# A change to a kernel

A Trainium2 kernel in raw Bass. Each change is traced through the code before it is run; then its result is given, and at the end why.

## The inputs

The reference program's inputs, by name, type and shape:

~~~text
L0_attn_u: float32 [4, 1024, 256]
L0_attn_in_w: float32 [256, 768]
L0_attn_in_b: float32 [768]
L0_attn_short_w: float32 [768, 3]
L0_attn_short_b: float32 [768]
L0_attn_mlp_w1: float32 [3, 64]
L0_attn_mlp_b1: float32 [64]
L0_attn_mlp_w2: float32 [64, 64]
L0_attn_mlp_b2: float32 [64]
L0_attn_mlp_w3: float32 [64, 64]
L0_attn_mlp_b3: float32 [64]
L0_attn_mlp_wo: float32 [64, 256]
L0_attn_freq: float32 [1, 64]
L0_attn_filt_bias: float32 [256]
L0_attn_out_w: float32 [256, 256]
L0_attn_out_b: float32 [256]
L0_ffn_w1: float32 [1024, 256]
L0_ffn_b1: float32 [1024]
L0_ffn_w2: float32 [256, 1024]
L0_ffn_b2: float32 [256]
L0_c: float32 [4, 256]
L0_wmod: float32 [256, 1536]
L1_attn_Wq: float32 [256, 1024]
L1_attn_Wk: float32 [256, 256]
L1_attn_Wv: float32 [256, 256]
L1_attn_Wo: float32 [1024, 256]
L1_ffn_Wr: float32 [256, 8]
L1_ffn_br: float32 [8]
L1_ffn_W1: float32 [8, 256, 256]
L1_ffn_b1: float32 [8, 256]
L1_ffn_W2: float32 [8, 256, 256]
L1_ffn_b2: float32 [8, 256]
L1_c: float32 [4, 256]
L1_wmod: float32 [256, 1536]
~~~

## The kernel

This version passes the check below. Parts that the changes do not touch are left out, as marked.

~~~python
from contextlib import ExitStack
import numpy as np
import concourse.bass as bass
from concourse import mybir
F32 = mybir.dt.float32
F32R = mybir.dt.float32r
U32 = mybir.dt.uint32
ALU = mybir.AluOpType
ACT = mybir.ActivationFunctionType
AX = mybir.AxisListType.X
P = 128
B, L, D = 4, 1024, 256
NT = L // P
ND = D // P
HALF = 512
NHALF = L // HALF
EPS = 1e-5
S = 256
NB = L // S
ST = S // P
FILT = 64
EMB = 3
INNER = 3 * D
FFN_TURN = 5
FFN_LOW = 4
HID = 1024
NH1 = HID // P
HEADS, KV, HD = 16, 4, 64
GQ = HEADS // KV
QCOL, KCOL, VCOL = 0, HEADS * HD, (HEADS + KV) * HD
QKV = (HEADS + 2 * KV) * HD
TURNS = 4 + 2 * (KV - 1)
SCALE = HD ** -0.5
MASKED = -1e30
QRING = 2
PRING = 8
EXPERTS, TOPK = 8, 2
E_ORDER = (4, 2, 5, 3, 0, 1)
PAIRS = ((0, 1), (1, 1), (0, 2), (1, 2), (0, 0), (0, 3), (1, 3), (2, 2), (2, 3), (3, 3))
POOL_PAIRS = ((1, 1), (1, 2), (1, 3), (2, 2))
DVE_PAIRS = tuple(p for p in PAIRS if p not in POOL_PAIRS)
LN_FFN, LN_ATT, LN_MOE, LN_NEXT = range(4)
NLOADED = 16
PI_DOWN = 3.1415925
TWO_PI_HI = 6.28125
TWO_PI_LO = float(2 * np.pi - 6.28125)
ROUND = float(1.5 * 2 ** 23)
def shape_constants():
# ... lines 49 to 66 left out
    rope = np.tile(np.stack([cos.T, sin.T], axis=1), (P // (HD // 2), 1, 1))
    c = lambda a: np.ascontiguousarray(a, dtype=np.float32)
    return {"fwd": c(fwd), "inv": c(inv), "zT": c(z.T), "decay": c(decay), "rope": c(rope)}
def adaln_hyena_binffn_gqa_moe(nc, d, out, gate_scratch, kf_scratch, q_scratch, k_scratch, scratch):
    es = ExitStack()
    with es:
        def sb(name, shape, dt=F32, stack=es):
            return stack.enter_context(nc.sbuf_tensor(name, shape, dt))
        def sem(name):
            return es.enter_context(nc.semaphore(name))
# ... lines 77 to 99 left out
        escale = sb("escale", [P, 2, D])
# ... lines 101 to 103 left out
        var = sb("var", [P, NT])
        rstd = sb("rstd", [P, NT])
        hT = sb("hT", [P, 2, ND, L], F32R)
        hfull = sb("hfull", [P, 2, HALF])
        hrow = sb("hrow", [P, NT, D])
        tmp = sb("tmp", [P, 2, 2, D])
        zT = tmp[0:EMB, :, :, :].rearrange("p a b n -> p (a b n)")
        gabs, gsgn = hfull[0:B, 0, :], hfull[0:B, 1, :]
        with ExitStack() as a:
# ... lines 113 to 149 left out
        with ExitStack() as a:
            with ExitStack() as a3:
# ... lines 152 to 155 left out
                k2 = sb("k2", [HD + 1, 2, L], F32R, a3)
                v1 = sb("v1", [P, KV, NT, HD + 1], F32, a3)
                pT = sb("pT", [P, PRING, HALF], F32, a3)
                split = sb("split", [P, 2, 2, HALF], F32R, a3)
                orow = sb("orow", [P, NT, P], F32, a3)
                mx = sb("mx", [P, 2, NT], F32, a3)
                nm = sb("nm", [P, 2, NT], F32, a3)
                nmr = sb("nmr", [NT, 2, P], F32R, a3)
                den = sb("den", [P, 2, 4], F32, a3)
        with ExitStack() as a:
# ... lines 166 to 177 left out
            topi = sb("topi", [1, 8], U32, a)
        def turned(k):
            n = k if k < 4 else 2 + k % 2
            return oT[:, 2 * n:2 * n + 2, :].rearrange("p a n -> p (a n)").rearrange("p (k n) -> p k n", n=HALF)
        def split_of(k):
            if k in (2,) or k >= 4:
                return split[:, :, :, :]
            at = 4 * (k % 3)
            return pT[:, at:at + 4, :].bitcast(F32R).rearrange("p (a e) n -> p a e n", a=2)
        ps = es.enter_context(nc.psum_tensor("ps", [P, 8, HALF], F32))
        bar = sem("bar")
        go = {e: sem("go_" + e) for e in ("tensor", "vector", "scalar", "gpsimd")}
        weights_stored = sem("weights_stored")
        stored = sem("stored")
        names = ["loaded", "loaded_filter", "loaded_c", "loaded_windows", "const_made", "filter_angle",
                 "filter_sine", "kern_done", "kf_done", "abs_done", "silu_done", "gate_rows", "gate_stored",
                 "mod_picked", "x_loaded", "x_next_loaded", "gates_loaded", "gates_mixed", "var_done",
                 "rstd_done", "hrow_done", "hT_done", "bias_added", "tap_made", "tap_done", "edge_done", "conv_done", "vx_done",
                 "vrow_done", "prod_done", "y_dve", "y_pool", "yv_done", "gelu_done", "g_lo_done", "h_lo_done",
                 "w1_split", "sgn_done", "raw_used", "loaded_raw", "l0_loaded", "rope_a", "rope_done", "rope_hi", "rope_lo",
                 "rope_stored0", "rope_stored1", "first_loaded", "q_loaded0", "q_loaded1", "k_loaded0", "k_loaded1",
                 "v_done", "nm_done", "nmr_done", "m_loaded0", "m_loaded1",
                 "exp_done", "masked_done", "o_done", "oT_done", "top_done", "w1_loaded0", "w1_loaded1",
                 "expert_loaded0", "expert_loaded1", "egelu_done", "x_done"]
        s = {}
# ... lines 203 to 209 left out
        def m_loaded(u):
            return s[f"m_loaded{u % QRING}"], 16 * (u // QRING + 1)
        def q_loaded(u):
            return s[f"q_loaded{u % QRING}"], 48 * (u // QRING + 1)
        def k_loaded(g):
            return s[f"k_loaded{g % 2}"], 48 * (g // 2 + 1)
        def rope_stored(k):
            return s[f"rope_stored{k % 2}"], 16 * (k // 2 + 1)
        class Banks:
            def __init__(self):
                self.reset()
            def reset(self):
                self.at, self.uses, self.frees, self.owner, self.chunk = 0, [0] * 8, [0] * 8, [None] * 8, {}
            def take(self, pe, key, n=1, until=None, at=None):
                if at is None:
                    while self.at % n:
# ... lines 226 to 241 left out
            def wait(self, eng, key):
                b, use = self.chunk[key]
                eng.wait_ge(ready[b], use)
                return b
        banks = {"setup": Banks(), "batch": Banks()}
        def part_ends(eng, name):
            eng.drain().then_inc(bar, 1)
            eng.wait_ge(go[name], 1)
            eng.sem_clear(go[name])
        def tapped(e):
            return {0: x0[:, e % ND, :], 1: x1[:, :], 2: vx[:, e % ND, :]}[e // ND]
        block = es.enter_context(nc.Block())
        @block.tensor
        def _(pe):
            mm, tr = nc.tensor.matmul, nc.tensor.transpose
            def split_mm(o, lhs, rhs, tiles):
                pairs = [(a, c, q) for q in range(tiles) for a, c in ((0, 0), (0, 1), (1, 0))]
                for n, (a, c, q) in enumerate(pairs):
                    i = mm(o, lhs(a, q), rhs(c, q), start=n == 0, stop=n == len(pairs) - 1)
                return i
            def sign_mm(o, lhs, rhs, pairs):
                for n, (a, q) in enumerate(pairs):
                    i = mm(o, lhs(a, q), rhs(a, q), start=n == 0, stop=n == len(pairs) - 1)
                return i
# ... lines 266 to 322 left out
            def normed(k, h):
                for dt in range(ND):
                    b = bk.take(pe, ("ln", k, h, dt), until=(s["hT_done"], (k * NHALF + h) * ND + dt + 1))
                    for u in range(4):
                        t = 4 * h + u
                        if dt == 0:
                            pe.wait_ge(s["hrow_done"], k * NT + t + 1)
                        i = tr(ps[:, b, u * P:(u + 1) * P], hrow[:, t, dt * P:(dt + 1) * P], ident[:, :])
                    i.then_inc(ready[b], 1)
# ... lines 332 to 335 left out
            def h_ready(k, h):
                pe.wait_ge(s["h_lo_done"], (k * NHALF + h + 1) * ND)
            def project(k, col):
                for e in range(2):
                    b = bk.take(pe, ("rope", k, e), until=(s["rope_a"], 2 * k + e + 1))
                    h, c = k % 2 if k >= 4 else k // 2, col + e * P
                    split_mm(ps[:, b, :], lambda a, q: wqkv[:, a, q, c:c + P],
                             lambda a, q: hT[:, a, q, h * HALF:(h + 1) * HALF], ND).then_inc(ready[b], 1)
            def project_values(h):
                for t in range(4 * h, 4 * h + 4, 2):
                    b = bk.take(pe, ("v", t), until=(s["v_done"], t // 2 + 1))
                    for u in range(2):
                        i = split_mm(ps[:, b, u * KV * HD:(u + 1) * KV * HD],
                                     lambda a, q: hT[:, a, q, (t + u) * P:(t + u + 1) * P],
                                     lambda a, q: wqkv[:, a, q, VCOL:QKV], ND)
                    i.then_inc(ready[b], 1)
            def score_rows(u, i):
                g, r, n = u // GQ, u % QRING, (i + 1) * P
                b = bk.take(pe, ("rows", u, i), 1 if n <= HALF else 2)
                if u == 0 and i == 0:
                    pe.wait_ge(s["first_loaded"], 16 * 6)
                elif i == (0 if u else 4):
                    pe.wait_ge(*q_loaded(u))
                    if u % GQ == 0:
                        pe.wait_ge(*k_loaded(g))
                for c in range(0, n, HALF):
                    e = min(n, c + HALF)
                    q = mm(ps[:, b + c // HALF, 0:e - c], qhh[:, r, i * P:(i + 1) * P], khl[:, g % 2, c:e],
                           start=True, stop=True)
                q.then_inc(ready[b], 1)
            def turn_maxima(u):
                b = bk.take(pe, ("nm", u), until=(s["nmr_done"], u + 1))
                pe.wait_ge(s["nm_done"], u + 1)
                tr(ps[0:NT, b, 0:P], nm[:, u % 2, :], ident[:, :]).then_inc(ready[b], 1)
            def score_cols(u, c, j):
                g, r = u // GQ, u % QRING
                lo, hi = max(c * HALF, j * P), (c + 1) * HALF
                b = bk.take(pe, ("cols", u, c, j), until=(s["exp_done"], 12 * u + 4 * c + j + 1))
                if c == 0 and j == 0:
                    pe.wait_ge(*m_loaded(u))
                mm(ps[:, b, 0:hi - lo], khl[:, g % 2, j * P:(j + 1) * P], qhh[:, r, lo:hi], start=True, stop=False)
                mm(ps[:, b, 0:hi - lo], k2[:, g % 2, j * P:(j + 1) * P], q2[:, r, lo:hi], start=False, stop=True)\
                    .then_inc(ready[b], 1)
            def values(u, c, i, b):
                g = u // GQ
                if i == 0 and u == 0:
                    pe.wait_ge(s["v_done"], NT // 2)
                pe.wait_ge(s["masked_done"], NT * u + i + 1)
                for j in range(i + 1):
                    lo = max(c * HALF, j * P)
                    slot = (12 * u + 4 * c + j) % PRING
                    q = mm(ps[:, b, (i % 4) * (HD + 1):(i % 4 + 1) * (HD + 1)],
                           pT[:, slot, i * P - lo:(i + 1) * P - lo], v1[:, g, j, :],
                           start=j == 0, stop=j == i)
                return q
            def turn_outputs(w):
                for h in range(NHALF):
                    b = bk.take(pe, ("o", w, h), until=(s["oT_done"], NHALF * w + h + 1))
                    pe.wait_ge(s["o_done"], 4 * w + 2 + h + 1)
                    for u in range(4):
                        i = tr(ps[:, b, u * P:(u + 1) * P], orow[:, 4 * h + u, :], ident[:, :])
                    i.then_inc(ready[b], 1)
            def gated_rows(dt):
                pe.wait_ge(s["vx_done"], dt + 1)
                for h in range(NHALF):
                    b = bk.take(pe, ("vrow", dt, h), until=(s["vrow_done"], dt * NHALF + h + 1), at=2 * dt + h)
                    for u in range(4):
                        i = tr(ps[:, b, u * P:(u + 1) * P], vx[:, dt, (4 * h + u) * P:(4 * h + u + 1) * P],
                               ident[:, :])
                    i.then_inc(ready[b], 1)
            def up_rows(n, e):
                for h in range(NHALF):
                    b = bk.take(pe, ("up", n, h), until=(s["conv_done"], n + 1), at=(2 * n + 4 * (n // 4)) % 8 + h)
                    split_mm(ps[:, b, :], lambda a, q: in_w[:, a, q, e * P:(e + 1) * P],
                             lambda a, q: hT[:, a, q, h * HALF:(h + 1) * HALF], ND).then_inc(ready[b], 1)
            def spectra(j):
                pe.wait_ge(s["vrow_done"], NHALF * (ND - 1) + j // 2 + 1)
                b = bk.take(pe, ("vf", j), 2, at=2 * j)
                for c in range(2):
                    for f in range(ST):
                        for q in range(ST):
                            i = mm(ps[:, b + c, f * D:(f + 1) * D], fwd[:, q, (ST * c + f) * P:(ST * c + f + 1) * P],
                                   vrow[:, ST * j + q, :], start=q == 0, stop=q == ST - 1)
                i.then_inc(ready[b], 1)
            def inverse(ip):
                pe.wait_ge(s["y_dve"], DVE_PAIRS.index((3, 3) if ip else (0, 0)) + 1)
                pe.wait_ge(s["y_pool"], POOL_PAIRS.index((2, 2) if ip else (1, 1)) + 1)
                for dt in range(ND):
                    b = bk.take(pe, ("y", ip, dt))
                    for u in range(2):
                        blk = 2 * ip + u
                        for q in range(2 * ST):
                            i = mm(ps[:, b, u * S:(u + 1) * S], Yf[:, blk, q // ST, q % ST, dt * P:(dt + 1) * P],
                                   inv[:, q, :], start=q == 0, stop=q == 2 * ST - 1)
                    i.then_inc(ready[b], 1)
            def long_out(h):
                pe.wait_ge(s["yv_done"], ND * (h + 1))
                for t in range(4 * h, 4 * h + 4, 2):
                    b = bk.take(pe, ("out0", t))
                    for u in range(2):
                        for q in range(ND):
                            i = mm(ps[:, b, u * D:(u + 1) * D], x0[:, q, (t + u) * P:(t + u + 1) * P], out_w[:, q, :],
                                   start=q == 0, stop=q == ND - 1)
                    i.then_inc(ready[b], 1)
            def route():
                h_ready(LN_MOE, 0)
                b = bk.take(pe, ("router",))
                split_mm(ps[0:1, b, 0:EXPERTS], lambda a, q: hT[:, a, q, 0:1], lambda a, q: wr[:, a, q, :], ND)\
                    .then_inc(ready[b], 1)
            with pe.Fori(0, B):
# ... lines 446 to 467 left out
                for t in range(0, NT, 2):
                    b = bk.take(pe, ("ffn2", t))
                    for u in range(2):
                        if u == 0 and t % 4 == 0:
                            pe.wait_ge(s["g_lo_done"], NH1 * (t // 4 + 1))
                        i = sign_mm(ps[:, b, u * D:(u + 1) * D],
                                    lambda a, q: gT[:, a, q, (t + u) * P:(t + u + 1) * P],
                                    lambda a, q: sgn2[:, q, :], [(a, q) for q in range(NH1) for a in range(2)])
                    i.then_inc(ready[b], 1)
                normed(LN_ATT, 0)
                h_ready(LN_ATT, 0)
                project(0, KCOL)
                project(1, QCOL)
                normed(LN_ATT, 1)
                project_values(0)
                h_ready(LN_ATT, 1)
                project(2, KCOL)
                project(3, QCOL)
                project_values(1)
                for i in range(NT):
                    score_rows(0, i)
                turn_maxima(0)
# ... lines 490 to 556 left out
        def _(act):
            A = nc.scalar.activation
# ... lines 559 to 565 left out
            A(sgn1[:, :, :], x[:, :, :].rearrange("p t n -> p (t n)").rearrange("p (q n) -> p q n", q=ND), ACT.Sign)\
                .then_inc(s["sgn_done"], 1)
            A(sgn2[:, :, :], w2T[:, :, :], ACT.Sign).then_inc(s["sgn_done"], 1)
            act.drain()
            A(w2T[:, :, :], w2T[:, :, :], ACT.Abs).then_inc(s["abs_done"], 1)
# ... lines 571 to 577 left out
            A(alpha2[:, :], ps[:, b, 0:D], ACT.Copy, scale=1.0 / HID).then_inc(freed[b], 1)
            def normed(k, h, mod):
                for dt in range(ND):
                    n = (k * NHALF + h) * ND + dt
                    b = bk.wait(act, ("ln", k, h, dt))
                    if n >= 2:
                        act.wait_ge(s["h_lo_done"], n - 1)
                    args = {"bias": mod[:, 0, dt:dt + 1], "scale": mod[:, 1, dt:dt + 1]}
                    A(hfull[:, n % 2, :], ps[:, b, :], ACT.Identity, **args)
                    A(hT[:, 0, dt, h * HALF:(h + 1) * HALF], ps[:, b, :], ACT.Identity, **args)\
                        .then_inc(s["hT_done"], 1)
# ... lines 589 to 591 left out
            part_ends(act, "scalar")
            bk = banks["batch"]
            def high(k):
                act.wait_ge(s["rope_done"], k + 1)
                if k >= 3:
                    act.wait_ge(*rope_stored({3: 0, 4: 2}.get(k, k - 1)))
                A(split_of(k)[:, 0], turned(k)[:, 0:2, :], ACT.Copy).then_inc(s["rope_hi"], 1)
            def turn_maxima(u):
                b = bk.wait(act, ("nm", u))
                if u >= 2:
                    act.wait_ge(*m_loaded(u - 2))
                A(nmr[:, u % 2, :], ps[0:NT, b, 0:P], ACT.Copy).then_inc(s["nmr_done"], 1)
            def exps(u, c, j):
                n = 12 * u + 4 * c + j
                lo = max(c * HALF, j * P)
                b = bk.wait(act, ("cols", u, c, j))
                if (c, j) == (0, 0) and u:
                    bk.wait(act, ("pv", u - 1, 1))
                if (c, j) == (1, PRING - 4):
                    bk.wait(act, ("pv", u, 0))
                A(pT[:, n % PRING, 0:(c + 1) * HALF - lo], ps[:, b, 0:(c + 1) * HALF - lo], ACT.Exp, scale=SCALE)\
                    .then_inc(s["exp_done"], 1)
            def value_rows(h):
                for t in range(4 * h, 4 * h + 4, 2):
                    b = bk.wait(act, ("v", t))
                    A(v1[:, :, t:t + 2, 0:HD].rearrange("p g t n -> p t g n"),
                      ps[:, b, :].rearrange("p (t g n) -> p t g n", t=2, g=KV), ACT.Copy).then_inc(s["v_done"], 1)
            def turn_outputs(w):
                act.wait_ge(s["rope_lo"], 4 if w < 4 else TURNS)
                for h in range(NHALF):
                    b = bk.wait(act, ("o", w, h))
                    A(oT[:, w, h * HALF:(h + 1) * HALF], ps[:, b, :], ACT.Copy).then_inc(s["oT_done"], 1)
            def gated_rows(dt):
                for h in range(NHALF):
                    b = bk.wait(act, ("vrow", dt, h))
                    A(vrow[:, 4 * h:4 * h + 4, dt * P:(dt + 1) * P],
                      ps[:, b, :].rearrange("p (t n) -> p t n", t=4), ACT.Copy).then_inc(s["vrow_done"], 1)
            with act.Fori(0, B):
                act.wait_ge(s["tap_made"], 1)
                for n, e in enumerate(E_ORDER):
# ... lines 632 to 636 left out
                    for h in range(NHALF):
                        b = bk.wait(act, ("up", n, h))
                        A(dst[:, h * HALF:(h + 1) * HALF], ps[:, b, :], ACT.Identity, scale=short_w[:, e, 2:3],
                          bias=tap_b[:, e:e + 1]).then_inc(s["tap_done"], 1)
                gated_rows(1)
                act.wait_ge(s["mod_picked"], 1)
                act.wait_ge(weights_stored, 16 * 4)
                normed(LN_FFN, 0, modb[:, 0, 2:4])
                for h in range(NHALF):
                    for n in range(NH1):
# ... lines 647 to 652 left out
                        A(gfull[:, m % 4, :], ps[:, b, :], ACT.Gelu, scale=alpha1[:, n:n + 1],
                          bias=ffn_b1[:, n:n + 1]).then_inc(s["gelu_done"], 1)
                for h in range(NHALF):
                    normed(LN_ATT, h, modb[:, 1, 0:2])
                high(0)
                high(1)
                value_rows(0)
                high(2)
                high(3)
                value_rows(1)
                turn_maxima(0)
                for u in range(HEADS):
                    w = u + 1
# ... lines 666 to 681 left out
                for k in range(TOPK):
                    act.wait_ge(s[f"expert_loaded{k}"], 16 * 3)
                    for h in range(NHALF):
                        for n in range(ND):
                            b = bk.wait(act, ("moe1", k, h, n))
                            A(geT[:, k * ND + n, h * HALF:(h + 1) * HALF], ps[:, b, :], ACT.Gelu,
                              bias=b1e[:, k, n:n + 1]).then_inc(s["egelu_done"], 1)
                for h in range(NHALF):
                    normed(LN_NEXT, h, modn)
                part_ends(act, "scalar")
        @block.vector
        def _(dve):
            V = nc.vector
# ... lines 695 to 747 left out
            def stats(src, tiles):
                for t in tiles:
                    V.bn_stats(stat[:, t, :], src[:, t, :])
            def normed(k, h, src):
                four = slice(4 * h, 4 * h + 4)
                dve.drain()
                for t in range(4 * h, 4 * h + 4):
                    V.bn_aggr(mv[:, t, :], stat[:, t, :])
                dve.drain()
                V.tensor_scalar(var[:, four], mv[:, four, 1], EPS, None, ALU.add).then_inc(s["var_done"], 1)
                dve.wait_ge(s["rstd_done"], k * NHALF + h + 1)
                for t in range(4 * h, 4 * h + 4):
                    V.tensor_scalar(hrow[:, t, :], src[:, t, :], mv[:, t, 0:1], rstd[:, t:t + 1],
                                    ALU.subtract, ALU.mult).then_inc(s["hrow_done"], 1)
            def h_low(k, h):
                for dt in range(ND):
                    n = (k * NHALF + h) * ND + dt
                    cols = slice(h * HALF, (h + 1) * HALF)
                    dve.wait_ge(s["hT_done"], n + 1)
                    V.tensor_tensor(hT[:, 1, dt, cols], hfull[:, n % 2, :], hT[:, 0, dt, cols].bitcast(F32),
                                    ALU.subtract).then_inc(s["h_lo_done"], 1)
            def split(dst, src, done=None):
                V.tensor_copy(dst[0], src)
                dve.drain()
                i = V.tensor_tensor(dst[1], src, dst[0].bitcast(F32), ALU.subtract)
                if done is not None:
                    i.then_inc(done, 1)
            def pick_first(bi):
                V.tensor_copy(modn[:, :, :].rearrange("p k t -> p (k t)"),
                              modT[:, 0, 0:2, :, :].rearrange("p k t b -> p (k t) b")[:, :, bass.ds(bi, 1)]
                              .rearrange("p n b -> p (n b)")).then_inc(s["mod_picked"], 1)
            dve.wait_ge(s["loaded_raw"], 16 * 3)
            split([in_w[:, a, :, :] for a in range(2)], wraw[:, :, 0:INNER], s["raw_used"])
            split([wr[:, a, :, :] for a in range(2)], wr_raw[:, :, :])
            dve.wait_ge(s["loaded_raw"], 16 * 4)
            split([wqkv[:, a, :, :] for a in range(2)], wraw[:, :, :])
            dve.drain()
# ... lines 785 to 790 left out
                h_low(0, h)
            part_ends(dve, "vector")
            bk = banks["batch"]
            def add_to_x(name, h, gate, bias=0, norm_follows=True):
                if bias:
                    dve.wait_ge(s["bias_added"], NHALF * (bias - 1) + h + 1)
                for t in range(4 * h, 4 * h + 4, 2):
                    b = bk.wait(dve, (name, t))
                    r = (t // 2) % 2
                    V.tensor_tensor(tmp[:, r, :, :], ps[:, b, :].rearrange("p (t n) -> p t n", t=2),
                                    gate.unsqueeze(1).broadcast_to([P, 2, D]), ALU.mult).then_inc(freed[b], 1)
                    dve.drain()
                    V.tensor_tensor(x[:, t:t + 2, :], x[:, t:t + 2, :], tmp[:, r, :, :], ALU.add)
                    if norm_follows:
                        dve.drain()
                        stats(x, (t, t + 1))
                dve.drain()
            def rotate(k):
                cols = slice(0, HALF) if (k % 2 if k >= 4 else k // 2) == 0 else slice(HALF, L)
                for e in range(2):
                    b = bk.wait(dve, ("rope", k, e))
                    V.tensor_tensor(turned(k)[:, 2 * e:2 * e + 2, :], ps[:, b, :].unsqueeze(1).broadcast_to([P, 2, HALF]),
                                    rope[:, :, cols], ALU.mult).then_inc(s["rope_a"], 1)
            def low(k):
                dve.wait_ge(s["rope_hi"], k + 1)
                V.tensor_tensor(split_of(k)[:, 1], turned(k)[:, 0:2, :], split_of(k)[:, 0].bitcast(F32), ALU.subtract)\
                    .then_inc(s["rope_lo"], 1)
            def row_maxima(u, i):
                n = (i + 1) * P
                b = bk.wait(dve, ("rows", u, i))
                v = (ps[:, b:b + 2, :].rearrange("p a n -> p (a n)") if n > HALF else ps[:, b, :])[:, 0:n]
                V.tensor_tensor_reduce(out=v, in0=v, in1=mrow[:, L - n:L], scale=1.0, scalar=-3e38, op0=ALU.add,
                                       op1=ALU.max, accum_out=mx[:, u % 2, i:i + 1]).then_inc(freed[b], 1)
            def negate(u):
                dve.drain()
                V.tensor_scalar(nm[:, u % 2, :], mx[:, u % 2, :], -1.0, None, ALU.mult).then_inc(s["nm_done"], 1)
            def normalise(u, c):
                b = bk.wait(dve, ("pv", u, c))
                v = ps[:, b, 0:4 * (HD + 1)].rearrange("p (i n) -> p i n", n=HD + 1)
                V.reciprocal(den[:, c, :], v[:, :, HD])
                dve.drain()
                if u >= 2 and u % 2 == 0:
                    dve.wait_ge(s["oT_done"], u)
                V.tensor_tensor(orow[:, 4 * c:4 * c + 4, (u % 2) * HD:(u % 2 + 1) * HD], v[:, :, 0:HD],
                                den[:, c, :].unsqueeze(2).broadcast_to([P, 4, HD]), ALU.mult)\
                    .then_inc(s["o_done"], 1)
            def skip_and_gate(ip):
                for dt in range(ND):
                    b = bk.wait(dve, ("y", ip, dt))
                    cols = slice(ip * HALF, (ip + 1) * HALF)
                    V.scalar_tensor_tensor(out=vx[:, dt, cols], in0=vx[:, dt, cols], scalar=filt_b[:, dt:dt + 1],
                                           in1=ps[:, b, :], op0=ALU.mult, op1=ALU.add).then_inc(freed[b], 1)
                    dve.drain()
                    V.tensor_tensor(x0[:, dt, cols], vx[:, dt, cols], x0[:, dt, cols], ALU.mult)\
                        .then_inc(s["yv_done"], 1)
            with dve.Fori(0, B) as bi:
# ... lines 847 to 908 left out
                for h in range(NHALF):
                    for n in range(NH1):
# ... lines 911 to 916 left out
                        dve.drain()
                        V.tensor_tensor(gT[:, 1, n, cols], gfull[:, m % 4, :], gT[:, 0, n, cols].bitcast(F32),
                                        ALU.subtract).then_inc(s["g_lo_done"], 1)
                for h in range(NHALF):
                    add_to_x("ffn2", h, escale[:, 0, :], bias=2)
                    if h:
                        h_low(LN_ATT, 0)
                    normed(LN_ATT, h, x)
                rotate(0)
                h_low(LN_ATT, 1)
                rotate(1)
                low(0)
                low(1)
                rotate(2)
                rotate(3)
                low(2)
                low(3)
                for i in range(NT):
                    row_maxima(0, i)
                negate(0)
                for u in range(HEADS):
# ... lines 938 to 948 left out
                    if w < HEADS:
                        for i in range(3, NT):
                            row_maxima(w, i)
                        if w >= 2:
                            dve.wait_ge(s["nmr_done"], w - 1)
                        negate(w)
                    if k:
# ... lines 956 to 986 left out
        def _(pool):
            G = nc.gpsimd
# ... lines 989 to 998 left out
            def normed(k, h):
                four = slice(4 * h, 4 * h + 4)
                pool.wait_ge(s["var_done"], k * NHALF + h + 1)
                G.tensor_tensor(rstd[:, four], var[:, four], neghalf[:, four], ALU.pow).then_inc(s["rstd_done"], 1)
# ... lines 1003 to 1017 left out
            def add_bias(h, n):
                for t in range(4 * h, 4 * h + 4, 2):
                    q = G.tensor_tensor(x[:, t:t + 2, :], x[:, t:t + 2, :],
                                        terms[:, n, :].unsqueeze(1).broadcast_to([P, 2, D]), ALU.add)
                q.then_inc(s["bias_added"], 1)
            def normed_then_bias(k, h, n):
                normed(k, h)
                pool.wait_ge(s["hrow_done"], k * NT + 4 * h + 4)
                add_bias(h, n)
            def mask(u, c, j):
                pool.wait_ge(s["exp_done"], 12 * u + 4 * c + j + 1)
                v = pT[:, (12 * u + 4 * c + j) % PRING, 0:P]
                G.affine_select(out=v, in_=v, compare_op=ALU.is_ge, fill=0.0, base=0, pattern=[[1, P]],
                                channel_multiplier=-1).then_inc(s["masked_done"], 1)
            def rotate(k):
                pool.wait_ge(s["rope_a"], 2 * k + 2)
                r = turned(k)
                G.tensor_tensor(r[:, 0, :], r[:, 0, :], r[:, 3, :], ALU.subtract)
                G.tensor_tensor(r[:, 1, :], r[:, 1, :], r[:, 2, :], ALU.add).then_inc(s["rope_done"], 1)
            with pool.Fori(0, B):
# ... lines 1038 to 1071 left out
                pool.drain()
                G.memset(k2[HD:HD + 1, :, :].bitcast(F32), 1.0)
                pool.drain()
                for k in range(4):
                    rotate(k)
                for u in range(HEADS):
                    for j in range(4):
# ... lines 1079 to 1099 left out
        def _(sp):
# ... lines 1101 to 1129 left out
            sp.wait_ge(s["sgn_done"], 1)
            dma(x[:, :, :], d["x"][0].rearrange("(t p) n -> p t n", p=P)).then_inc(s["x_loaded"], 16)
            sp.wait_ge(s["raw_used"], 1)
            dma(wraw[:, :, :], d["wqkv"]).then_inc(s["loaded_raw"], 16)
            flat = {n: t for n, t in (("in_w", in_w[:, :, :, :].rearrange("p a q n -> p (a q n)")),
                                      ("sgn1", sgn1[:, :, :].rearrange("p q n -> p (q n)")),
                                      ("sgn2", sgn2[:, :, :].rearrange("p q n -> p (q n)")))}
            sp.wait_ge(s["sgn_done"], 2)
            for n in flat:
                dma(scratch[n], flat[n].bitcast(F32)).then_inc(weights_stored, 16)
            sp.wait_ge(s["kf_done"], 1)
            dma(kf_scratch, Kf[:, :, :, :, :].rearrange("p m c f n -> p (m c f n)")).then_inc(weights_stored, 16)
            sp.wait_ge(s["gate_stored"], 16)
            def clear():
                sp.wait_ge(bar, 4)
                sp.sem_clear(range(nums[0], nums[-1] + 1))
                sp.sem_clear(bar)
                for e in go:
                    sp.sem_inc(go[e], 1)
            clear()
            sp.sem_inc(stored, 16)
            with sp.Fori(0, B) as bi:
                sp.wait_ge(stored, 16)
                sp.sem_clear(stored)
                dma(x[:, :, :], d["x"][bass.ds(bi, 1), :, :].rearrange("a (t p) n -> p (a t) n", p=P))\
                    .then_inc(s["x_loaded"], 16)
                dma(gates[:, :, :].rearrange("p k n -> p (k n)"),
                    gate_scratch[bass.ds(bi, 1), :].broadcast_to([P, 4 * D])).then_inc(s["gates_loaded"], 16)
                def store(k):
                    sp.wait_ge(s["rope_lo"], k + 1)
                    if k in (0, 2):
                        to = k_scratch[:, :, k // 2 * HALF:(k // 2 + 1) * HALF]
                    else:
                        h, g = (k // 2, 0) if k < 4 else (k % 2, k // 2 - 1)
                        to = q_scratch[g % 2, :, :, h * HALF:(h + 1) * HALF]
                    dma(to, split_of(k).rearrange("p a e n -> p (a e) n").bitcast(F32))\
                        .then_inc(rope_stored(k)[0], 16)
                def load_key(g, cols, done):
                    one = k_scratch[g * 32:(g + 1) * 32, :, cols]
                    dma(khl[0:HD, g % 2, cols].bitcast(F32), one[:, 0:2]).then_inc(done, 16)
                    dma(khl[HD:P, g % 2, cols].bitcast(F32), one[:, 2:4]).then_inc(done, 16)
                    dma(k2[0:HD, g % 2, cols].bitcast(F32), one[:, 0:2]).then_inc(done, 16)
                def load_query(u, cols, done):
                    g, j, r = u // GQ, u % GQ, u % QRING
                    one = q_scratch[g % 2, j * 32:(j + 1) * 32, :, cols]
                    for half in (0, HD):
                        dma(qhh[half:half + HD, r, cols].bitcast(F32), one[:, 0:2]).then_inc(done, 16)
                    dma(q2[0:HD, r, cols].bitcast(F32), one[:, 2:4]).then_inc(done, 16)
                for h in range(NHALF):
                    cols = slice(h * HALF, (h + 1) * HALF)
                    store(2 * h)
                    store(2 * h + 1)
                    sp.wait_ge(*rope_stored(2 * h))
                    load_key(0, cols, s["k_loaded0"] if h else s["first_loaded"])
                    sp.wait_ge(*rope_stored(2 * h + 1))
                    load_query(0, cols, s["q_loaded0"] if h else s["first_loaded"])
                every = slice(0, L)
                for u in range(HEADS):
                    w, g = u + 1, u // GQ
                    sp.wait_ge(s["nmr_done"], u + 1)
                    dma(q2[HD:HD + 1, u % QRING, :].bitcast(F32), nmr[:, u % 2, :].bitcast(F32))\
                        .then_inc(m_loaded(u)[0], 16)
                    if w < HEADS:
                        if u:
                            sp.wait_ge(s["exp_done"], 12 * u)
                        if w % GQ == 0:
                            for k in range(2 * (w // GQ) + 2, 2 * (w // GQ) + 4):
                                sp.wait_ge(*rope_stored(k))
                        load_query(w, every, q_loaded(w)[0])
                    if u % GQ == 0 and g + 1 < KV:
                        load_key(g + 1, every, k_loaded(g + 1)[0])
                    if u % GQ == 1 and g + 1 < KV:
                        store(2 * g + 4)
                    if u % GQ == 2 and g + 1 < KV:
                        store(2 * g + 5)
                sp.wait_ge(s["top_done"], 1)
                chosen = [bass.ds(nc.sync.value_load(topi[0:1, k:k + 1], min_val=0, max_val=EXPERTS - 1), 1)
                          for k in range(TOPK)]
                for k, one in enumerate(chosen):
                    dma(w1e[:, k, :, :], d["W1"][one].rearrange("e p q n -> p (e q) n")).then_inc(s[f"w1_loaded{k}"], 16)
                for k, one in enumerate(chosen):
                    for dst, src in ((w2e[:, k, :, :], d["W2"][one].rearrange("e p q n -> p (e q) n")),
                                     (b1e[:, k, :], d["b1"][one].rearrange("e p q -> p (e q)")),
                                     (b2e[:, k, :], d["b2"][one, :].broadcast_to([P, D]))):
                        dma(dst, src, allow_slow_non_contiguous=True).then_inc(s[f"expert_loaded{k}"], 16)
                dma(xn[:, :, :], d["x"][bass.ds((bi + 1) % B, 1), :, :].rearrange("a (t p) n -> p (a t) n", p=P))\
                    .then_inc(s["x_next_loaded"], 16)
                banks["batch"].wait(sp, ("out1", NT - 2))
                sp.wait_ge(weights_stored, 16 * 4)
                for dst, src in ([(flat[n].bitcast(F32), scratch[n]) for n in flat]
                                 + [(Kf[:, :, :, :, :].rearrange("p m c f n -> p (m c f n)"), kf_scratch),
                                    (out_w[:, :, :], d["out_w"]), (fwd[:, :, :], d["fwd"][:, 0]),
                                    (inv[:, :, :], d["inv"])]):
                    dma(dst, src).then_inc(s["l0_loaded"], 16)
                sp.wait_ge(s["l0_loaded"], 16 * 7)
                sp.wait_ge(s["x_done"], 1)
                dma(out[bass.ds(bi, 1), :, :].rearrange("a (t p) n -> p (a t) n", p=P), x[:, :, :])\
                    .then_inc(stored, 16)
                clear()
            sp.wait_ge(stored, 16)
INPUTS = ["L0_attn_mlp_w1", "L0_attn_mlp_w2", "L0_attn_mlp_w3", "L0_attn_mlp_wo"]
def layouts(v):
    g = {n: np.ascontiguousarray(v[n]) for n in v}
    tiles = lambda a, n: np.ascontiguousarray(a.reshape(n, P, -1).transpose(1, 0, 2))
# ... lines 1234 to 1266 left out
def kernel(**inputs):
# ... lines 1268 to 1272 left out
    d = {n: nc.dram_tensor(f"in_{n}", a.shape, mybir.dt.from_np(a.dtype), kind="ExternalInput").ap()
         for n, a in arrays.items()}
    out = nc.dram_tensor("out", (B, L, D), F32, kind="ExternalOutput").ap()
    gate_scratch = nc.dram_tensor("gate_scratch", (B, 4 * D), F32, kind="Internal").ap()
    kf_scratch = nc.dram_tensor("kf_scratch", (P, NB * 2 * ST * D), F32, kind="Internal").ap()
    scratch = {n: nc.dram_tensor(f"{n}_scratch", (P, w), F32, kind="Internal").ap()
               for n, w in (("in_w", 2 * ND * INNER), ("sgn1", ND * HID), ("sgn2", NH1 * D))}
    q_scratch = nc.dram_tensor("q_scratch", (2, P, 4, L), F32, kind="Internal").ap()
    k_scratch = nc.dram_tensor("k_scratch", (P, 4, L), F32, kind="Internal").ap()
# ... lines 1282 to 1285 left out
~~~

## The check

Each version is built for the chip and then run in the instruction-level simulator with its race detector on. The run must end, and the outputs must be finite and agree with the reference within bounds. A version can fail by a data race, a semaphore race, a deadlock, NaN or inf, wrong values, a read of memory that it has not written, or a refusal by the build. The simulator fills memory that was never written with NaN and refuses most reads of bytes that still belong to an earlier tile.

## Change 1, to the kernel above

~~~diff
--- before.py
+++ after.py
@@ -32,7 +32,7 @@
 TURNS = 4 + 2 * (KV - 1)
 SCALE = HD ** -0.5
 MASKED = -1e30
-QRING = 2
+QRING = 3
 PRING = 8
 EXPERTS, TOPK = 8, 2
 E_ORDER = (4, 2, 5, 3, 0, 1)
@@ -104,9 +104,10 @@
         var = sb("var", [P, NT])
         rstd = sb("rstd", [P, NT])
         hT = sb("hT", [P, 2, ND, L], F32R)
-        hfull = sb("hfull", [P, 2, HALF])
         hrow = sb("hrow", [P, NT, D])
-        tmp = sb("tmp", [P, 2, 2, D])
+        work = sb("work", [P, 4, HALF])
+        hfull = work[:, 0:2, :]
+        tmp = work[:, 2:4, :].rearrange("p r (t n) -> p r t n", t=2)
         zT = tmp[0:EMB, :, :, :].rearrange("p a b n -> p (a b n)")
         gabs, gsgn = hfull[0:B, 0, :], hfull[0:B, 1, :]
         with ExitStack() as a:
@@ -156,7 +157,6 @@
                 k2 = sb("k2", [HD + 1, 2, L], F32R, a3)
                 v1 = sb("v1", [P, KV, NT, HD + 1], F32, a3)
                 pT = sb("pT", [P, PRING, HALF], F32, a3)
-                split = sb("split", [P, 2, 2, HALF], F32R, a3)
                 orow = sb("orow", [P, NT, P], F32, a3)
                 mx = sb("mx", [P, 2, NT], F32, a3)
                 nm = sb("nm", [P, 2, NT], F32, a3)
@@ -180,10 +180,20 @@
             n = k if k < 4 else 2 + k % 2
             return oT[:, 2 * n:2 * n + 2, :].rearrange("p a n -> p (a n)").rearrange("p (k n) -> p k n", n=HALF)
         def split_of(k):
-            if k in (2,) or k >= 4:
-                return split[:, :, :, :]
-            at = 4 * (k % 3)
-            return pT[:, at:at + 4, :].bitcast(F32R).rearrange("p (a e) n -> p a e n", a=2)
+            if k < 2:
+                whole = pT[:, 4 * k:4 * k + 4, :]
+            elif k % 2 == 0:
+                whole = hrow[:, :, :].rearrange("p t n -> p (t n)").rearrange("p (x n) -> p x n", x=4)
+            else:
+                whole = work[:, :, :]
+            return whole.bitcast(F32R).rearrange("p (a e) n -> p a e n", a=2)
+        def flat_split(k):
+            return split_of(k).rearrange("p a e n -> p (a e) n").bitcast(F32)
+        def stored_at(k):
+            if k in (0, 2):
+                return k_scratch[:, :, k // 2 * HALF:(k // 2 + 1) * HALF]
+            h, g = (k // 2, 0) if k < 4 else (k % 2, k // 2 - 1)
+            return q_scratch[g % 2, :, :, h * HALF:(h + 1) * HALF]
         ps = es.enter_context(nc.psum_tensor("ps", [P, 8, HALF], F32))
         bar = sem("bar")
         go = {e: sem("go_" + e) for e in ("tensor", "vector", "scalar", "gpsimd")}
@@ -194,9 +204,10 @@
                  "mod_picked", "x_loaded", "x_next_loaded", "gates_loaded", "gates_mixed", "var_done",
                  "rstd_done", "hrow_done", "hT_done", "bias_added", "tap_made", "tap_done", "edge_done", "conv_done", "vx_done",
                  "vrow_done", "prod_done", "y_dve", "y_pool", "yv_done", "gelu_done", "g_lo_done", "h_lo_done",
-                 "w1_split", "sgn_done", "raw_used", "loaded_raw", "l0_loaded", "rope_a", "rope_done", "rope_hi", "rope_lo",
-                 "rope_stored0", "rope_stored1", "first_loaded", "q_loaded0", "q_loaded1", "k_loaded0", "k_loaded1",
-                 "v_done", "nm_done", "nmr_done", "m_loaded0", "m_loaded1",
+                 "w1_split", "sgn_done", "raw_used", "loaded_raw", "l0_loaded", "rope_a", "rope_done", "rope_done_dve", "rope_hi",
+                 "rope_lo", "part_stored", "rest_stored0", "rest_stored1", "rope_stored0", "rope_stored1", "first_loaded", "q_loaded0",
+                 "q_loaded1", "q_loaded2", "k_loaded0", "k_loaded1", "v_done", "nm_done", "nmr_done", "m_loaded0",
+                 "m_loaded1", "m_loaded2",
                  "exp_done", "masked_done", "o_done", "oT_done", "top_done", "w1_loaded0", "w1_loaded1",
                  "expert_loaded0", "expert_loaded1", "egelu_done", "x_done"]
         s = {}
@@ -214,7 +225,9 @@
         def k_loaded(g):
             return s[f"k_loaded{g % 2}"], 48 * (g // 2 + 1)
         def rope_stored(k):
-            return s[f"rope_stored{k % 2}"], 16 * (k // 2 + 1)
+            return s[f"rope_stored{k % 2}"], 16 * (k // 2 - 1)
+        def rope_sum(k):
+            return (s["rope_done_dve"], k // 2 + 1) if k in (1, 3) else (s["rope_done"], k // 2 + 1 if k < 4 else k - 1)
         class Banks:
             def __init__(self):
                 self.reset()
@@ -470,20 +483,21 @@
                     for u in range(2):
                         if u == 0 and t % 4 == 0:
                             pe.wait_ge(s["g_lo_done"], NH1 * (t // 4 + 1))
+                        if (t, u) == (NT - 2, 1):
+                            normed(LN_ATT, 0)
                         i = sign_mm(ps[:, b, u * D:(u + 1) * D],
                                     lambda a, q: gT[:, a, q, (t + u) * P:(t + u + 1) * P],
                                     lambda a, q: sgn2[:, q, :], [(a, q) for q in range(NH1) for a in range(2)])
                     i.then_inc(ready[b], 1)
-                normed(LN_ATT, 0)
                 h_ready(LN_ATT, 0)
                 project(0, KCOL)
                 project(1, QCOL)
                 normed(LN_ATT, 1)
-                project_values(0)
                 h_ready(LN_ATT, 1)
                 project(2, KCOL)
                 project(3, QCOL)
-                project_values(1)
+                for h in range(NHALF):
+                    project_values(h)
                 for i in range(NT):
                     score_rows(0, i)
                 turn_maxima(0)
@@ -592,9 +606,11 @@
             part_ends(act, "scalar")
             bk = banks["batch"]
             def high(k):
-                act.wait_ge(s["rope_done"], k + 1)
-                if k >= 3:
-                    act.wait_ge(*rope_stored({3: 0, 4: 2}.get(k, k - 1)))
+                act.wait_ge(*rope_sum(k))
+                if k in (4, 5):
+                    act.wait_ge(s["rest_stored1"], 16 * 2)
+                elif k >= 6:
+                    act.wait_ge(*rope_stored(k - 2))
                 A(split_of(k)[:, 0], turned(k)[:, 0:2, :], ACT.Copy).then_inc(s["rope_hi"], 1)
             def turn_maxima(u):
                 b = bk.wait(act, ("nm", u))
@@ -607,10 +623,15 @@
                 b = bk.wait(act, ("cols", u, c, j))
                 if (c, j) == (0, 0) and u:
                     bk.wait(act, ("pv", u - 1, 1))
+                if (u, c, j) == (0, 0, 0):
+                    act.wait_ge(s["rest_stored0"], 16 * 2)
                 if (c, j) == (1, PRING - 4):
                     bk.wait(act, ("pv", u, 0))
                 A(pT[:, n % PRING, 0:(c + 1) * HALF - lo], ps[:, b, 0:(c + 1) * HALF - lo], ACT.Exp, scale=SCALE)\
                     .then_inc(s["exp_done"], 1)
+            def store_rest(k):
+                act.wait_ge(s["rope_lo"], k + 1)
+                nc.scalar.dma_start(stored_at(k)[32:P], flat_split(k)[32:P]).then_inc(s["rest_stored0"], 16)
             def value_rows(h):
                 for t in range(4 * h, 4 * h + 4, 2):
                     b = bk.wait(act, ("v", t))
@@ -656,10 +677,12 @@
                     normed(LN_ATT, h, modb[:, 1, 0:2])
                 high(0)
                 high(1)
-                value_rows(0)
                 high(2)
+                store_rest(0)
                 high(3)
-                value_rows(1)
+                store_rest(1)
+                for h in range(NHALF):
+                    value_rows(h)
                 turn_maxima(0)
                 for u in range(HEADS):
                     w = u + 1
@@ -791,10 +814,10 @@
                 h_low(0, h)
             part_ends(dve, "vector")
             bk = banks["batch"]
-            def add_to_x(name, h, gate, bias=0, norm_follows=True):
+            def add_to_x(name, h, gate, bias=0, norm_follows=True, tiles=None):
                 if bias:
                     dve.wait_ge(s["bias_added"], NHALF * (bias - 1) + h + 1)
-                for t in range(4 * h, 4 * h + 4, 2):
+                for t in tiles or range(4 * h, 4 * h + 4, 2):
                     b = bk.wait(dve, (name, t))
                     r = (t // 2) % 2
                     V.tensor_tensor(tmp[:, r, :, :], ps[:, b, :].rearrange("p (t n) -> p t n", t=2),
@@ -811,6 +834,12 @@
                     b = bk.wait(dve, ("rope", k, e))
                     V.tensor_tensor(turned(k)[:, 2 * e:2 * e + 2, :], ps[:, b, :].unsqueeze(1).broadcast_to([P, 2, HALF]),
                                     rope[:, :, cols], ALU.mult).then_inc(s["rope_a"], 1)
+            def turn_and_add(k):
+                dve.drain()
+                r = turned(k)
+                V.tensor_tensor(r[:, 0, :], r[:, 0, :], r[:, 3, :], ALU.subtract)
+                V.tensor_tensor(r[:, 1, :], r[:, 1, :], r[:, 2, :], ALU.add).then_inc(s["rope_done_dve"], 1)
+                dve.drain()
             def low(k):
                 dve.wait_ge(s["rope_hi"], k + 1)
                 V.tensor_tensor(split_of(k)[:, 1], turned(k)[:, 0:2, :], split_of(k)[:, 0].bitcast(F32), ALU.subtract)\
@@ -917,18 +946,21 @@
                         dve.drain()
                         V.tensor_tensor(gT[:, 1, n, cols], gfull[:, m % 4, :], gT[:, 0, n, cols].bitcast(F32),
                                         ALU.subtract).then_inc(s["g_lo_done"], 1)
-                for h in range(NHALF):
-                    add_to_x("ffn2", h, escale[:, 0, :], bias=2)
-                    if h:
-                        h_low(LN_ATT, 0)
-                    normed(LN_ATT, h, x)
+                add_to_x("ffn2", 0, escale[:, 0, :], bias=2)
+                normed(LN_ATT, 0, x)
+                add_to_x("ffn2", 1, escale[:, 0, :], bias=2, tiles=(4,))
+                h_low(LN_ATT, 0)
+                add_to_x("ffn2", 1, escale[:, 0, :], bias=2, tiles=(6,))
+                normed(LN_ATT, 1, x)
                 rotate(0)
+                rotate(1)
                 h_low(LN_ATT, 1)
-                rotate(1)
+                turn_and_add(1)
                 low(0)
                 low(1)
                 rotate(2)
                 rotate(3)
+                turn_and_add(3)
                 low(2)
                 low(3)
                 for i in range(NT):
@@ -1072,7 +1104,7 @@
                 pool.drain()
                 G.memset(k2[HD:HD + 1, :, :].bitcast(F32), 1.0)
                 pool.drain()
-                for k in range(4):
+                for k in (0, 2):
                     rotate(k)
                 for u in range(HEADS):
                     for j in range(4):
@@ -1155,15 +1187,14 @@
                     .then_inc(s["x_loaded"], 16)
                 dma(gates[:, :, :].rearrange("p k n -> p (k n)"),
                     gate_scratch[bass.ds(bi, 1), :].broadcast_to([P, 4 * D])).then_inc(s["gates_loaded"], 16)
+                def store_part(k):
+                    sp.wait_ge(s["rope_lo"], k + 1)
+                    dma(stored_at(k)[0:32], flat_split(k)[0:32]).then_inc(s["part_stored"], 16)
+                def store_rest(k):
+                    dma(stored_at(k)[32:P], flat_split(k)[32:P]).then_inc(s["rest_stored1"], 16)
                 def store(k):
                     sp.wait_ge(s["rope_lo"], k + 1)
-                    if k in (0, 2):
-                        to = k_scratch[:, :, k // 2 * HALF:(k // 2 + 1) * HALF]
-                    else:
-                        h, g = (k // 2, 0) if k < 4 else (k % 2, k // 2 - 1)
-                        to = q_scratch[g % 2, :, :, h * HALF:(h + 1) * HALF]
-                    dma(to, split_of(k).rearrange("p a e n -> p (a e) n").bitcast(F32))\
-                        .then_inc(rope_stored(k)[0], 16)
+                    dma(stored_at(k), flat_split(k)).then_inc(rope_stored(k)[0], 16)
                 def load_key(g, cols, done):
                     one = k_scratch[g * 32:(g + 1) * 32, :, cols]
                     dma(khl[0:HD, g % 2, cols].bitcast(F32), one[:, 0:2]).then_inc(done, 16)
@@ -1177,31 +1208,38 @@
                     dma(q2[0:HD, r, cols].bitcast(F32), one[:, 2:4]).then_inc(done, 16)
                 for h in range(NHALF):
                     cols = slice(h * HALF, (h + 1) * HALF)
-                    store(2 * h)
-                    store(2 * h + 1)
-                    sp.wait_ge(*rope_stored(2 * h))
+                    store_part(2 * h)
+                    sp.wait_ge(s["part_stored"], 16 * (2 * h + 1))
                     load_key(0, cols, s["k_loaded0"] if h else s["first_loaded"])
-                    sp.wait_ge(*rope_stored(2 * h + 1))
+                    store_part(2 * h + 1)
+                    sp.wait_ge(s["part_stored"], 16 * (2 * h + 2))
                     load_query(0, cols, s["q_loaded0"] if h else s["first_loaded"])
                 every = slice(0, L)
                 for u in range(HEADS):
-                    w, g = u + 1, u // GQ
+                    g = u // GQ
                     sp.wait_ge(s["nmr_done"], u + 1)
+                    if u >= QRING:
+                        sp.wait_ge(s["exp_done"], 12 * (u - QRING + 1))
                     dma(q2[HD:HD + 1, u % QRING, :].bitcast(F32), nmr[:, u % 2, :].bitcast(F32))\
                         .then_inc(m_loaded(u)[0], 16)
-                    if w < HEADS:
-                        if u:
-                            sp.wait_ge(s["exp_done"], 12 * u)
-                        if w % GQ == 0:
-                            for k in range(2 * (w // GQ) + 2, 2 * (w // GQ) + 4):
-                                sp.wait_ge(*rope_stored(k))
-                        load_query(w, every, q_loaded(w)[0])
+                    if u == 0:
+                        store_rest(2)
+                        store_rest(3)
+                        for half in range(2):
+                            sp.wait_ge(s[f"rest_stored{half}"], 16 * 2)
                     if u % GQ == 0 and g + 1 < KV:
                         load_key(g + 1, every, k_loaded(g + 1)[0])
                     if u % GQ == 1 and g + 1 < KV:
                         store(2 * g + 4)
                     if u % GQ == 2 and g + 1 < KV:
                         store(2 * g + 5)
+                        for k in (2 * g + 4, 2 * g + 5):
+                            sp.wait_ge(*rope_stored(k))
+                    for w in ((1, 2) if u == 0 else (u + 2,)):
+                        if w < HEADS:
+                            if w >= QRING:
+                                sp.wait_ge(s["exp_done"], 12 * (w - QRING + 1))
+                            load_query(w, every, q_loaded(w)[0])
                 sp.wait_ge(s["top_done"], 1)
                 chosen = [bass.ds(nc.sync.value_load(topi[0:1, k:k + 1], min_val=0, max_val=EXPERTS - 1), 1)
                           for k in range(TOPK)]
~~~

### Trace

1. The diff, hunk by hunk.
   - QRING goes 2→3, which gives q_loaded2 and m_loaded2.
   - hfull and tmp become views of `work [P,4,HALF]`.
   - The buffer `split` goes away.
   - `split_of` uses pT for k=0,1, hrow for even k≥2 and work for odd k≥3. `flat_split` and `stored_at` are new.
   - There are six new semaphores. `rope_stored` is renumbered and `rope_sum` is added.
   - PE moves normed(LN_ATT,0) into the last ffn2 bank and runs project_values last.
   - ACT gets new waits in `high` and `exps`, and two DMAs (`store_rest`).
   - DVE splits `add_to_x`, moves h_low, and adds `turn_and_add` for k=1,3.
   - Pool rotates only k=0,2 up front.
   - SP splits the stores and loads queries two turns ahead.

2. Space and views. `split` held 2·2·512·4 = 8192 bytes per partition. The declarations of qhh and q2 are left out; if both are sized by QRING, each grows by L·4 = 4096 bytes, so the net is zero. `work` is 8192 bytes, equal to hfull (4096) plus tmp (4096). zT merges strides 512, 256, 1, which are contiguous. hrow holds 2048 floats, viewed as 4×512. The F32R bitcast applies to fp32 bytes and every start is at partition 0 for ACT and DVE. The DMA slices [0:32] and [32:P] start at a partition of dim 0, as the Trainium skill's SBUF page requires.

3. PE inside ffn2. At t=6, u=1, normed(LN_ATT,0) takes two other banks. Does it wait on something behind itself? It needs hrow_done from DVE's first half, which needs only ffn2 t=0 and t=2. The u=0 group in bank b is already stopped, and the transposes leave its bits alone because they are in other banks. DVE then runs tile 4, h_low(LN_ATT,0) (needs hT_done from ACT after those transposes) and tile 6. No cycle. Taking ffn2 as banks a..a+3, the order becomes ln0 a+4,5; rope0 a+6,7; rope1 a,a+1; ln1 a+2,3; rope2 a+4,5; rope3 a+6,7; v a..a+3. Each has its previous owner released by hT_done, rope_a or freed.

4. DVE and ACT, first rotations. DVE: rotate(0), rotate(1), h_low(LN_ATT,1), turn_and_add(1), low(0), low(1), rotate(2), rotate(3), turn_and_add(3). project(1) precedes normed(LN_ATT,1) on PE, so rotate(1) is reachable. low(0) needs rope_hi≥1, from high(0) on Pool's rope_done≥1. low(1) needs high(1) on rope_done_dve≥1. high(2) needs rope_done≥2, after rope_a≥6. high(3) needs rope_done_dve≥2. Later k gives rope_done≥k−1: k=4→3 and k=9→8, and Pool makes 2+6 = 8. The counts agree. turn_and_add drains before reading rotate's output, and its two operations touch disjoint slices.

5. hrow and work as split targets. Can high(2) overwrite hrow while PE reads it? Pool's rope_a≥6 comes from DVE after PE's project(2), which follows normed(LN_ATT,1), and matmuls complete in program order per the Trainium skill's tensor engine page. For work, DVE's last reads (add_to_x, h_low) precede turn_and_add(3), whose increment high(3) awaits. Both overwrites are ordered.

6. Store semaphores. part_stored is waited on at 16, 32, 48, 64 with one DMA outstanding each time. rest_stored0 has two ACT DMAs and is only awaited at 32; rest_stored1 has two SP DMAs, also awaited at 32. The full sum leaves no early pass of the kind the DMA page warns about. rope_stored(4),(5)=16, (6),(7)=32, (8),(9)=48, and SP waits each pair before the next store.
   - high(4), high(5) wait rest_stored1≥32. SP issued those after part_stored, so the parts are covered too.
   - high(6) waits rope_stored(4), the last read of hrow; high(7) waits rope_stored(5), for work.

7. pT under the first exps. ACT's own rests are covered by rest_stored0≥32. Partitions 0:32 are read by SP's part DMAs: cols(0,0,0) needs m_loaded(0), issued after part_stored reached 64. Both halves are ordered before the exp.

8. Scratch contents. load_key(0) and load_query(0) read partitions 0:32, exactly the stored part. load_key(1) and queries 1, 2 follow SP's waits for both rests at 32. Query 4 follows rope_stored(4),(5) at u=2. store(6) at u=5 overwrites q_scratch[0]; its last reader, load_query(3), was awaited by PE before rows of turn 3, which nmr_done≥6 is behind.

9. Query ring. At u=0, w=1,2 fill slots 1,2. At u=1, w=3 goes to slot 0 after exp_done≥12, so turn 0 is finished. At u=7, w=9 enters slot 0 (turn 6) after exp_done≥84 = 12·7. At u=13, w=15 waits 156. At u=14,15 nothing is loaded. The m row at u=3 waits exp_done≥12. ACT's nmr reuse waits m_loaded(u−2) under the new modulus, and that semaphore rises again only at u+1, after nmr_done. No count mixes.

10. Deadlock on SP. At u=2 the order is m(2), store(5), wait for stores 4 and 5, q4 after exp_done≥24. Before the change store(5) also preceded the wait for nmr_done≥4, and query 3 is already loaded at u=1 after store(4), as it was after store(4) before. No new backward dependence shows.

11. Key ring. At u=4, load_key(2) overwrites slot 0 of khl and k2, which turn 3 reads in score_cols. The removed block waited `exp_done` ≥ 12·4 = 48 before this load. Now the strongest earlier exp wait is 36 (w=5 at u=3), plus nmr_done≥5. Does nmr_done≥5 imply cols(3,1,7) is complete? It does if PE issues turn_maxima(4) after the last score_cols(3,…), because matmuls complete in order. PE's order alone does not show it if turn_maxima(4) is earlier. PE's turn loop and ACT's are left out, so this is open. The visible DVE code runs row_maxima(w,3..7) and then negate(w) late in the turn, which fits a late turn_maxima but does not prove it. The same question recurs at u=8 with load_key(3) and turn 7.

12. End of attention. DVE's next tmp and hrow writes depend on the last heads' output, which depends on query 12, loaded after rope_stored(8),(9)≥48. The stores out of hrow and work are finished by then. All new semaphores reach their final count in some wait before `clear()`. The address shift inside a3 alters which FFN bytes lie under k2 and v1; Pool's wait before its memset is left out.

13. Weighing. Every new alias and count in the printed lines closes. The riskiest new access is load_key(2) at u=4 without exp_done≥48; the line that would close it is `sp.wait_ge(s["nmr_done"], u + 1)`, given a late turn_maxima on PE. If it does not, the first failure would be a data race on khl or k2. The forecast leans to a pass.

Verdict before the run: it passes the check (chance of passing: 69 in 100).

### Result

The version passed the check. It also gave the right result on a Trainium2 chip.

## Why change 1 passed

A near version failed with a semaphore race:

~~~text
SemaphoreRace: Activation (I-3212) waits for semaphore $154 rest_stored >= 32, which can be met by Activation (I-3195) (incremented it to 16), Activation (I-3199) (incremented it to 32) and also by SP (I-5441) (incremented it to 48), SP (I-5442) (incremented it to 64): on hardware the wait may pass after either.
~~~

From that version to this one:

~~~diff
--- before.py
+++ after.py
@@ -206,5 +206,5 @@
                  "vrow_done", "prod_done", "y_dve", "y_pool", "yv_done", "gelu_done", "g_lo_done", "h_lo_done",
                  "w1_split", "sgn_done", "raw_used", "loaded_raw", "l0_loaded", "rope_a", "rope_done", "rope_done_dve", "rope_hi",
-                 "rope_lo", "part_stored", "rest_stored", "rope_stored0", "rope_stored1", "first_loaded", "q_loaded0",
+                 "rope_lo", "part_stored", "rest_stored0", "rest_stored1", "rope_stored0", "rope_stored1", "first_loaded", "q_loaded0",
                  "q_loaded1", "q_loaded2", "k_loaded0", "k_loaded1", "v_done", "nm_done", "nmr_done", "m_loaded0",
                  "m_loaded1", "m_loaded2",
@@ -609,5 +609,5 @@
                 act.wait_ge(*rope_sum(k))
                 if k in (4, 5):
-                    act.wait_ge(s["rest_stored"], 16 * 4)
+                    act.wait_ge(s["rest_stored1"], 16 * 2)
                 elif k >= 6:
                     act.wait_ge(*rope_stored(k - 2))
@@ -625,5 +625,5 @@
                     bk.wait(act, ("pv", u - 1, 1))
                 if (u, c, j) == (0, 0, 0):
-                    act.wait_ge(s["rest_stored"], 16 * 2)
+                    act.wait_ge(s["rest_stored0"], 16 * 2)
                 if (c, j) == (1, PRING - 4):
                     bk.wait(act, ("pv", u, 0))
@@ -632,5 +632,5 @@
             def store_rest(k):
                 act.wait_ge(s["rope_lo"], k + 1)
-                nc.scalar.dma_start(stored_at(k)[32:P], flat_split(k)[32:P]).then_inc(s["rest_stored"], 16)
+                nc.scalar.dma_start(stored_at(k)[32:P], flat_split(k)[32:P]).then_inc(s["rest_stored0"], 16)
             def value_rows(h):
                 for t in range(4 * h, 4 * h + 4, 2):
@@ -1192,5 +1192,5 @@
                     dma(stored_at(k)[0:32], flat_split(k)[0:32]).then_inc(s["part_stored"], 16)
                 def store_rest(k):
-                    dma(stored_at(k)[32:P], flat_split(k)[32:P]).then_inc(s["rest_stored"], 16)
+                    dma(stored_at(k)[32:P], flat_split(k)[32:P]).then_inc(s["rest_stored1"], 16)
                 def store(k):
                     sp.wait_ge(s["rope_lo"], k + 1)
@@ -1226,5 +1226,6 @@
                         store_rest(2)
                         store_rest(3)
-                        sp.wait_ge(s["rest_stored"], 16 * 4)
+                        for half in range(2):
+                            sp.wait_ge(s[f"rest_stored{half}"], 16 * 2)
                     if u % GQ == 0 and g + 1 < KV:
                         load_key(g + 1, every, k_loaded(g + 1)[0])
~~~

The place easiest to break is the reuse of `pT`. `store_rest(0)` and `store_rest(1)` are issued from ACT and read `pT[32:P]`, and the first `Exp` overwrites it. SP issues its own `store_rest(2)` and `store_rest(3)` after `nmr_done` ≥ 1. ACT has issued its two stores by then, but nothing says they have completed.

The version keeps this right with `act.wait_ge(s["rest_stored0"], 16 * 2)`. Only ACT's two DMAs increment that semaphore, so 32 means both have landed. SP's stores count on `rest_stored1`, which `high(4)` and `high(5)` await at 32 before `hrow` and `work` are overwritten. SP awaits both before it loads from the other partitions.

The near version counted all four on `rest_stored`. Its message names the wait for 32, which I-3195 and I-3199 on Activation can meet and also I-5441 and I-5442 on SP. The Exp could then start while an ACT store still reads `pT`. The rule is the message's. The Trainium skill's DMA page gives the chip side: DMAs in flight that share a semaphore can fill each other's count. The near version on a chip: not run.

The trace in hindsight. The forecast was right. Step 6 decided it: "rest_stored0 has two ACT DMAs and is only awaited at 32; rest_stored1 has two SP DMAs". Step 7 tied that wait to `pT`, so the near version's fault was closed for its true reason. One clause of step 3 is too narrow: the banks of ln0 and rope0 were, as far as the printed lines show, last owned by the FFN's up projection, whose ACT read increments `gelu_done`, not `hT_done`, `rope_a` or `freed`. This does not touch the verdict. Step 11 correctly found 36 as the strongest earlier `exp_done` wait, against 48 before the change, and left open the order of `turn_maxima(4)` on PE, whose lines are left out. The race detector reported nothing there; the printed lines still do not show the ordering. Steps 3, 10 and 12 also leaned on left-out lines (`take`, the turn loops, Pool's wait before its memset). Step 13 ranked the key load above the shared-count risk.

To carry over. When a store is split between two issuing queues, check for every wait below the total whether the other queue's DMAs can supply its count, which they can when their increments are ordered neither after the wait nor after the increments it counts; if so, add that order or give each queue its own semaphore.
